# Base products of tiles 2 to 13: high and low weight parts interleaved in one SBUF tensor and multiplied by one 512-column matmul per chunk, with the low part added to x separately on the vector engine

A Trainium2 kernel in raw Bass, reviewed for correctness before it was run.

## The reference

~~~python
import numpy as np
import jax
import jax.numpy as jnp
def _softmax(x, axis=-1):
    return jax.nn.softmax(x, axis=axis)
def _gelu(x):
    return jax.nn.gelu(x, approximate=True)
def _silu(x):
    return jax.nn.silu(x)
def _sigmoid(x):
    return jax.nn.sigmoid(x)
def _layernorm(x, axis=-1, eps=1e-05):
    m = jnp.mean(x, axis=axis, keepdims=True)
    v = jnp.var(x, axis=axis, keepdims=True)
    return (x - m) / jnp.sqrt(v + eps)
def _scatter_add(tgt, idx, src, axis=0):
    return tgt.at[idx].add(src)
def _segment_sum(src, seg, n):
    return jax.ops.segment_sum(src, seg, n)
kernel_name = 'mk_cond_resid_d1_seqx_r8_9592f3'
def setup_inputs(seed: int=0):
    np.random.seed(seed)
    _w = jnp.asarray
    def _rec_inputs():
        import jax
        import jax.numpy as jnp
        _rk = jax.random.key(seed)
        x = -0.000125 + 0.9999 * jax.random.normal(jax.random.fold_in(_rk, 1), (64, 32, 512), jnp.float32)
        _lenS = 32 - jax.random.randint(jax.random.fold_in(_rk, 7), (64,), 0, max(1, 32 // 4) + 1, jnp.int32)
        _lenS2 = 32 - jax.random.randint(jax.random.fold_in(_rk, 8), (64,), 0, max(1, 32 // 4) + 1, jnp.int32)
        itok_B_0_7 = jax.random.randint(jax.random.fold_in(_rk, 11), (64,), 0, 8, jnp.int32)
        return (x, itok_B_0_7)
    x, itok_B_0_7 = _rec_inputs()
    def _L0_cond_setup():
        import jax, jax.numpy as jnp
        import numpy as np
        TOP_K = 2
        LANG_BIAS = 5.0
        SCALING = 32.0 / 16.0
        LANGUAGE_PAD_ID = -1
        key = jax.random.key(seed)
        ks = jax.random.split(key, 6)
        B, T, D, O, E, R = (4, 256, 512, 512, 8, 16)
        x = jax.random.normal(ks[0], (B, T, D), dtype=jnp.float32)
        language_ids = jax.random.randint(ks[1], (B,), 0, E).astype(jnp.int64)
        W = jax.random.normal(ks[2], (O, D), dtype=jnp.float32) * (1.0 / np.sqrt(D))
        Wr = jax.random.normal(ks[3], (E, D), dtype=jnp.float32) * (1.0 / np.sqrt(D))
        A = jax.random.normal(ks[4], (E, R, D), dtype=jnp.float32) * (1.0 / np.sqrt(D))
        Bm = jax.random.normal(ks[5], (O, R), dtype=jnp.float32) * 0.0
        Bm = jnp.broadcast_to(Bm, (E, O, R)) + jax.random.normal(ks[5], (E, O, R), dtype=jnp.float32) * 0.02
        return {'x': x, 'language_ids': language_ids, 'W': W, 'Wr': Wr, 'A': A, 'B': Bm}
    _L0_cond_all = _L0_cond_setup()
    _L0_cond_in = {k: v for k, v in _L0_cond_all.items() if k in ('W', 'Wr', 'A', 'B')}
    del _L0_cond_all
    return {'x': x, 'itok_B_0_7': itok_B_0_7, 'L0_cond_W': _L0_cond_in['W'], 'L0_cond_Wr': _L0_cond_in['Wr'], 'L0_cond_A': _L0_cond_in['A'], 'L0_cond_B': _L0_cond_in['B']}
def reference(x, itok_B_0_7, L0_cond_W, L0_cond_Wr, L0_cond_A, L0_cond_B):
    import jax
    import jax.numpy as jnp
    def _L0_cond_ref(x, language_ids, W, Wr, A, B):
        import jax, jax.numpy as jnp
        import numpy as np
        TOP_K = 2
        LANG_BIAS = 5.0
        SCALING = 32.0 / 16.0
        LANGUAGE_PAD_ID = -1
        base = jnp.einsum('btd,od->bto', x, W)
        E = Wr.shape[0]
        logits = jnp.einsum('btd,ed->bte', x.astype(jnp.float32), Wr.astype(jnp.float32))
        expert_targets = language_ids
        valid = expert_targets >= 0
        tgt = jnp.where(valid, expert_targets, 0)
        bias = jax.nn.one_hot(tgt, E, dtype=logits.dtype) * LANG_BIAS
        bias = jnp.where(valid[:, None], bias, 0.0)
        logits = logits + bias[:, None, :]
        topw, topi = jax.lax.top_k(logits, TOP_K)
        weights = jax.nn.softmax(topw, axis=-1)
        gates = jnp.sum(jax.nn.one_hot(topi, E, dtype=weights.dtype) * weights[..., None], axis=-2)
        gates = gates.astype(x.dtype)
        h = jnp.einsum('btd,erd->bter', x, A)
        lora_out = jnp.einsum('bter,bte,eor->bto', h, gates, B)
        return base + SCALING * lora_out
    x = x + _L0_cond_ref(x, itok_B_0_7, L0_cond_W, L0_cond_Wr, L0_cond_A, L0_cond_B)
    return x
_drawn_inputs = setup_inputs
def setup_inputs(seed=0):
    import zlib
    import numpy as np
    out = dict(_drawn_inputs(seed))
    spreads = {}
    factors = {'L0_cond_Wr': 5.002}
    for name, (base, spread) in spreads.items():
        noise = np.random.default_rng([zlib.crc32(name.encode()), seed]).standard_normal(out[name].shape)
        drawn = base * np.exp(spread * noise) if base else spread * noise
        out[name] = jnp.asarray(drawn.astype(out[name].dtype))
    for name, factor in factors.items():
        out[name] = (out[name] * factor).astype(out[name].dtype)
    return out
~~~

## The kernel before

This version passed the check below.

~~~python
import concourse.bass as bass
from concourse import mybir
from contextlib import ExitStack
FP32 = mybir.dt.float32
FP32R = mybir.dt.float32r
BF16 = mybir.dt.bfloat16
I32 = mybir.dt.int32
U32 = mybir.dt.uint32
ALU = mybir.AluOpType
ACT = mybir.ActivationFunctionType
P = 128
SEQS, SEQ_LEN, D = 64, 32, 512
O = 512
E, R = 8, 16
TOKENS = SEQS * SEQ_LEN
TILES = TOKENS // P
KC = D // P
BANK = 512
ER = E * R
BASE = O // 2
REST = O - BASE
HEADS = REST + ER + E
SLOTS = 3
LANG_BIAS = 5.0
SCALING = 2.0
WARM_UP = 7
WIDTH = HEADS + BASE
FIRST = (0, 1)
FIRST_X = len(FIRST) * P
IDS = 4
GROUPS = 4
GROUPED = GROUPS * SLOTS
def cond_resid_program(nc: bass.Bass, first: bass.AP, xT: bass.AP, x: bass.AP,
                       b: bass.AP, out: bass.AP):
    ctx = ExitStack()
    with ctx:
        def sb(name, shape, dt=FP32):
            return ctx.enter_context(nc.sbuf_tensor(name, shape, dt))
        def ps(name):
            return ctx.enter_context(nc.psum_tensor(name, [P, BANK], FP32))
        def sem(name):
            return ctx.enter_context(nc.semaphore(name))
        first_sb = sb("first_sb", [P, KC, FIRST_X + IDS + WIDTH])
        xT_sb = sb("xT_sb", [P, TILES - len(FIRST), KC * P])
        x_sb = sb("x_sb", [P, TILES, D])
        out_sb = sb("out_sb", [P, TILES, O])
        w_hi = sb("w_hi", [P, KC, WIDTH], FP32R)
        w_lo = sb("w_lo", [P, KC, WIDTH], FP32R)
        b_sb = sb("b_sb", [ER, O])
        b_hi = sb("b_hi", [ER, O], FP32R)
        b_lo = sb("b_lo", [ER, O], FP32R)
        expert = sb("expert", [P, E], I32)
        bias = sb("bias", [P, E])
        ident = sb("ident", [P, P])
        x_hi = sb("x_hi", [P, SLOTS, KC * P], FP32R)
        x_lo = sb("x_lo", [P, SLOTS, KC * P], FP32R)
        gh = [sb(f"gh{s}", [P, ER]) for s in range(SLOTS)]
        ghT_hi = [sb(f"ghT_hi{s}", [ER, P], FP32R) for s in range(SLOTS)]
        ghT_lo = [sb(f"ghT_lo{s}", [ER, P], FP32R) for s in range(SLOTS)]
        logits = sb("logits", [P, E])
        top = sb("top", [P, E])
        top_at = sb("top_at", [P, E], U32)
        top_atf = sb("top_atf", [P, 2])
        e2 = sb("e2", [P, 1])
        den = sb("den", [P, 1])
        rden = sb("rden", [P, 1])
        second = sb("second", [P, E])
        gate = sb("gate", [P, E])
        base_ps = [ps(f"base_ps{s}") for s in range(SLOTS)]
        heads_ps = [ps(f"heads_ps{s}") for s in range(SLOTS)]
        ghT_ps = ps("ghT_ps")
        warm_ps = ps("warm_ps")
        x_landed = sem("x_landed")
        xT_third = sem("xT_third")
        xT_group = sem("xT_group")
        x_group = sem("x_group")
        xT_last = sem("xT_last")
        x_last = sem("x_last")
        wh_landed = sem("wh_landed")
        wb_landed = sem("wb_landed")
        wb1_landed = sem("wb1_landed")
        chunk_landed = [sem(f"chunk_landed{k}") for k in range(1, KC)]
        b_landed = sem("b_landed")
        out_stored = sem("out_stored")
        ident_zeroed = sem("ident_zeroed")
        ident_made = sem("ident_made")
        expert_made = sem("expert_made")
        bias_made = sem("bias_made")
        wh_hi_made = sem("wh_hi_made")
        w_hi_made = sem("w_hi_made")
        w_lo_made = sem("w_lo_made")
        b_hi_made = sem("b_hi_made")
        b_lo_made = sem("b_lo_made")
        chunk_hi_made = sem("chunk_hi_made")
        chunk_lo_made = sem("chunk_lo_made")
        x_hi_made = sem("x_hi_made")
        x_lo_made = sem("x_lo_made")
        heads_done = sem("heads_done")
        base_done = sem("base_done")
        logits_made = sem("logits_made")
        top_made = sem("top_made")
        top_at_made = sem("top_at_made")
        top_atf_made = sem("top_atf_made")
        e2_made = sem("e2_made")
        den_made = sem("den_made")
        rden_made = sem("rden_made")
        second_made = sem("second_made")
        gate_made = sem("gate_made")
        gh_made = sem("gh_made")
        transposed = sem("transposed")
        ghT_hi_made = sem("ghT_hi_made")
        ghT_lo_made = sem("ghT_lo_made")
        lora_heads_done = sem("lora_heads_done")
        lora_base_done = sem("lora_base_done")
        heads_read = sem("heads_read")
        out_made = sem("out_made")
        last_x_placed = sem("last_x_placed")
        heads_cols, base_cols, all_cols = slice(0, HEADS), slice(HEADS, WIDTH), slice(0, WIDTH)
        chunks = [slice(k * P, (k + 1) * P) for k in range(KC)]
        first_x = [first_sb[:, k, 0:FIRST_X].rearrange("p (t c) -> p t c", c=P) for k in range(KC)]
        ids_at = FIRST_X
        ids_sb = first_sb[:, 0, ids_at:ids_at + 1].bitcast(I32)
        w_sb = first_sb[:, :, FIRST_X + IDS:]
        w = first[:, :, FIRST_X + IDS:]
        block = ctx.enter_context(nc.Block())
        @block.sync
        def _(sp):
            def load(dst, src, t, n, landed):
                sp.dma_start(dst[:, bass.ds(t, n), :], src[:, bass.ds(t, n), :]).then_inc(landed, 16)
            def store(t, n):
                sp.dma_start(out[:, bass.ds(t, n), :], out_sb[:, bass.ds(t, n), :]).then_inc(out_stored, 16)
            def load_xT(t, n, landed):
                load(xT_sb, xT, t - len(FIRST), n, landed)
            sp.dma_start(first_sb[:, 0, 0:FIRST_X + IDS], first[:, 0, 0:FIRST_X + IDS]).then_inc(x_landed, 16)
            sp.dma_start(w_sb[:, 0, base_cols], w[:, 0, base_cols]).then_inc(wb_landed, 16)
            sp.dma_start(w_sb[:, 1, base_cols], w[:, 1, base_cols]).then_inc(wb1_landed, 16)
            for k in range(2, KC):
                sp.dma_start(first_sb[:, k, :], first[:, k, :]).then_inc(chunk_landed[k - 1], 16)
            load_xT(2, 1, xT_third)
            sp.dma_start(b_sb[:, :], b).then_inc(b_landed, 16)
            load_xT(3, SLOTS, xT_group)
            load(x_sb, x, 0, SLOTS, x_group)
            with sp.Fori(0, GROUPS - 2) as g:
                sp.wait_ge(xT_group, 16 * g + 16)
                sp.wait_ge(x_group, 16 * g + 16)
                load_xT(SLOTS * g + 3 + SLOTS, SLOTS, xT_group)
                load(x_sb, x, SLOTS * g + SLOTS, SLOTS, x_group)
            sp.wait_ge(x_group, 16 * (GROUPS - 1))
            load(x_sb, x, GROUPED - SLOTS, SLOTS, x_group)
            load_xT(GROUPED, TILES - GROUPED, xT_last)
            load(x_sb, x, GROUPED, TILES - GROUPED, x_last)
            with sp.Fori(0, GROUPS) as g:
                sp.wait_ge(out_made, SLOTS * g + SLOTS)
                store(SLOTS * g, SLOTS)
            for t in range(GROUPED, TILES - 2):
                sp.wait_ge(out_made, t + 1)
                store(t, 1)
            for t in range(TILES - 2, TILES):
                sp.wait_ge(heads_read, t + 1)
                sp.dma_start(out[:, t, BASE:O], out_sb[:, t, BASE:O]).then_inc(out_stored, 16)
                sp.wait_ge(out_made, t + 1)
                sp.dma_start(out[:, t, 0:BASE], out_sb[:, t, 0:BASE]).then_inc(out_stored, 16)
            sp.wait_ge(out_stored, 16 * (GROUPS + TILES - 2 - GROUPED + 4))
        @block.gpsimd
        def _(pool):
            nc.gpsimd.memset(ident[:, :], 0.0).then_inc(ident_zeroed, 1)
            nc.gpsimd.iota(expert[:, :], pattern=[[1, E]], base=0, channel_multiplier=0).then_inc(expert_made, 1)
            pool.wait_ge(ident_zeroed, 1)
            nc.gpsimd.affine_select(out=ident[:, :], in_=ident[:, :], compare_op=ALU.not_equal, fill=1.0, base=0,
                                    pattern=[[-1, P]], channel_multiplier=1).then_inc(ident_made, 1)
            def x_lower(t, s):
                pool.wait_ge(x_hi_made, t - 1)
                nc.gpsimd.tensor_tensor(x_lo[:, s, :], xT_sb[:, t - len(FIRST), :], x_hi[:, s, :].bitcast(FP32),
                                        ALU.subtract).then_inc(x_lo_made, 1)
            def chunk_lower(k, tiles):
                nc.gpsimd.tensor_tensor(x_lo[:, tiles, chunks[k]], first_x[k][:, tiles, :],
                                        x_hi[:, tiles, chunks[k]].bitcast(FP32), ALU.subtract).then_inc(chunk_lo_made, 1)
            for k in range(KC):
                pool.wait_ge(chunk_hi_made, k + 1)
                if k == 1:
                    chunk_lower(k, slice(0, 1))
                    chunk_lower(k, slice(1, 2))
                else:
                    chunk_lower(k, slice(0, 2))
            pool.wait_ge(b_lo_made, 1)
            x_lower(2, 2)
            with pool.Fori(0, GROUPS) as g:
                for j in range(3, 3 + SLOTS):
                    x_lower(SLOTS * g + j, j % SLOTS)
            for t in range(3 + GROUPED, TILES):
                x_lower(t, t % SLOTS)
        @block.scalar
        def _(act):
            def chunk_upper(k):
                nc.scalar.activation(x_hi[:, 0:2, chunks[k]], first_x[k], ACT.Copy).then_inc(chunk_hi_made, 1)
            def w_upper(k, cols):
                nc.scalar.activation(w_hi[:, k, cols], w_sb[:, k, cols], ACT.Copy).then_inc(w_hi_made, 1)
            def x_upper(t, s, landed, count):
                act.wait_ge(landed, count)
                if not (isinstance(t, int) and t < SLOTS):
                    act.wait_ge(base_done, t - SLOTS + 1)
                nc.scalar.activation(x_hi[:, s, :], xT_sb[:, t - len(FIRST), :], ACT.Copy).then_inc(x_hi_made, 1)
            def ghT_upper(t, s, src=ghT_ps):
                act.wait_ge(transposed, t + 1)
                nc.scalar.activation(ghT_hi[s][:, :], src[:, 0:P], ACT.Copy).then_inc(ghT_hi_made, 1)
            def exponential(t):
                act.wait_ge(top_made, t + 1)
                nc.scalar.activation(e2[:, :], top[:, 0:1], ACT.Exp, scale=-1.0,
                                     bias=top[:, 1:2]).then_inc(e2_made, 1)
            act.dma_start(w_sb[:, 0, heads_cols], w[:, 0, heads_cols]).then_inc(wh_landed, 16)
            act.dma_start(first_sb[:, 1, 0:FIRST_X + IDS + HEADS],
                          first[:, 1, 0:FIRST_X + IDS + HEADS]).then_inc(chunk_landed[0], 16)
            act.wait_ge(x_landed, 16)
            chunk_upper(0)
            act.wait_ge(wb_landed, 16)
            w_upper(0, base_cols)
            for k in range(1, KC):
                act.wait_ge(chunk_landed[k - 1], 16)
                chunk_upper(k)
                if k == 1:
                    act.wait_ge(wb1_landed, 16)
                    w_upper(k, base_cols)
                else:
                    w_upper(k, all_cols)
            x_upper(2, 2, xT_third, 16)
            act.wait_ge(b_landed, 16)
            nc.scalar.activation(b_hi[:, :], b_sb[:, :], ACT.Copy).then_inc(b_hi_made, 1)
            exponential(0)
            def step(t, j, landed, count):
                x_upper(t + 1, (j + 1) % SLOTS, landed, count)
                ghT_upper(t - 1, (j - 1) % SLOTS)
                exponential(t)
            exponential(1)
            ghT_upper(0, 0)
            with act.Fori(0, GROUPS - 1) as g:
                for j in range(2, 2 + SLOTS):
                    step(SLOTS * g + j, j, xT_group, 16 * g + 16)
            for t in range(GROUPED - 1, TILES - 1):
                step(t, t, xT_last, 16)
            last = TILES - 1
            act.wait_ge(x_last, 16)
            act.wait_ge(out_made, last - SLOTS + 1)
            nc.scalar.activation(base_ps[last % SLOTS][:, 0:BASE], x_sb[:, last, 0:BASE],
                                 ACT.Copy).then_inc(last_x_placed, 1)
            exponential(last)
            ghT_upper(last - 1, (last - 1) % SLOTS)
            ghT_upper(last, last % SLOTS, warm_ps)
        @block.vector
        def _(dve):
            def ghT_lower(t, s, src=ghT_ps):
                dve.wait_ge(ghT_hi_made, t + 1)
                nc.vector.tensor_tensor(ghT_lo[s][:, :], src[:, 0:P], ghT_hi[s][:, :].bitcast(FP32),
                                        ALU.subtract).then_inc(ghT_lo_made, 1)
            def best_two(t, s):
                dve.wait_ge(heads_done, t + 1)
                nc.vector.tensor_tensor(logits[:, :], heads_ps[s][:, HEADS - E:HEADS], bias[:, :],
                                        ALU.add).then_inc(logits_made, 1)
                dve.wait_ge(bias_made, 1)
                dve.wait_ge(logits_made, t + 1)
                nc.vector.max(top[:, :], logits[:, :]).then_inc(top_made, 1)
                dve.wait_ge(bias_made, 1)
                dve.wait_ge(top_made, t + 1)
                nc.vector.max_index(top_at[:, :], top[:, :], logits[:, :]).then_inc(top_at_made, 1)
                dve.wait_ge(top_at_made, t + 1)
                nc.vector.tensor_copy(top_atf[:, :], top_at[:, 0:2]).then_inc(top_atf_made, 1)
                dve.wait_ge(e2_made, t + 1)
                nc.vector.tensor_scalar(den[:, :], e2[:, :], 1.0, 1.0 / SCALING, ALU.add, ALU.mult).then_inc(den_made, 1)
            def gates(t):
                dve.wait_ge(top_atf_made, t + 1)
                nc.vector.tensor_scalar(second[:, :], expert[:, :], top_atf[:, 1:2], e2[:, :],
                                        ALU.is_equal, ALU.mult).then_inc(second_made, 1)
                dve.wait_ge(den_made, t + 1)
                nc.vector.reciprocal(rden[:, :], den[:, :]).then_inc(rden_made, 1)
                dve.wait_ge(second_made, t + 1)
                nc.vector.scalar_tensor_tensor(gate[:, :], expert[:, :], top_atf[:, 0:1], second[:, :],
                                               ALU.is_equal, ALU.add).then_inc(gate_made, 1)
            def gated(t, s):
                dve.wait_ge(rden_made, t + 1)
                dve.wait_ge(gate_made, t + 1)
                nc.vector.scalar_tensor_tensor(
                    gh[s][:, :].rearrange("p (e r) -> p e r", r=R),
                    heads_ps[s][:, REST:REST + ER].rearrange("p (e r) -> p e r", r=R), rden[:, :],
                    gate[:, :].rearrange("p (e a) -> p e a", a=1).to_broadcast([P, E, R]),
                    ALU.mult, ALU.mult).then_inc(gh_made, 1)
            def out_rest(t, s, landed, count):
                dve.wait_ge(lora_heads_done, t + 1)
                dve.wait_ge(landed, count)
                nc.vector.tensor_tensor(out_sb[:, t, BASE:O], heads_ps[s][:, 0:REST], x_sb[:, t, BASE:O],
                                        ALU.add).then_inc(heads_read, 1)
            def out_base(t, s):
                dve.wait_ge(lora_base_done, t + 1)
                nc.vector.tensor_tensor(out_sb[:, t, 0:BASE], base_ps[s][:, 0:BASE], x_sb[:, t, 0:BASE],
                                        ALU.add).then_inc(out_made, 1)
            def step(t, j, landed, count):
                s, before = j % SLOTS, (j - 1) % SLOTS
                ghT_lower(t - 1, before)
                best_two(t, s)
                gates(t)
                gated(t, s)
                out_rest(t - 1, before, landed, count)
                out_base(t - 1, before)
            def w_lower(k, cols):
                nc.vector.tensor_tensor(w_lo[:, k, cols], w_sb[:, k, cols], w_hi[:, k, cols].bitcast(FP32),
                                        ALU.subtract).then_inc(w_lo_made, 1)
            def heads_upper(k):
                nc.vector.tensor_copy(w_hi[:, k, heads_cols], w_sb[:, k, heads_cols]).then_inc(wh_hi_made, 1)
            dve.wait_ge(wh_landed, 16)
            heads_upper(0)
            dve.wait_ge(wh_hi_made, 1)
            w_lower(0, heads_cols)
            dve.wait_ge(w_hi_made, 1)
            w_lower(0, base_cols)
            dve.wait_ge(expert_made, 1)
            dve.wait_ge(x_landed, 16)
            nc.vector.tensor_scalar(bias[:, :], expert[:, :], ids_sb, LANG_BIAS, ALU.is_equal,
                                    ALU.mult).then_inc(bias_made, 1)
            dve.wait_ge(chunk_landed[0], 16)
            heads_upper(1)
            dve.wait_ge(wh_hi_made, 2)
            w_lower(1, heads_cols)
            dve.wait_ge(w_hi_made, 2)
            w_lower(1, base_cols)
            for k in range(2, KC):
                dve.wait_ge(w_hi_made, k + 1)
                w_lower(k, heads_cols)
                w_lower(k, base_cols)
            dve.wait_ge(b_hi_made, 1)
            nc.vector.tensor_tensor(b_lo[:, :], b_sb[:, :], b_hi[:, :].bitcast(FP32),
                                    ALU.subtract).then_inc(b_lo_made, 1)
            best_two(0, 0)
            gates(0)
            gated(0, 0)
            best_two(1, 1)
            ghT_lower(0, 0)
            gates(1)
            gated(1, 1)
            out_rest(0, 0, x_group, 16)
            out_base(0, 0)
            step(2, 2, x_group, 16)
            step(3, 3, x_group, 16)
            with dve.Fori(1, GROUPS) as g:
                for j in range(1, 1 + SLOTS):
                    step(SLOTS * g + j, j, x_group, 16 * g + 16)
            for t in range(GROUPED + 1, TILES - 2):
                step(t, t, x_last, 16)
            t0, t1, t2 = range(TILES - 3, TILES)
            s0, s1, s2 = t0 % SLOTS, t1 % SLOTS, t2 % SLOTS
            ghT_lower(t0, s0)
            best_two(t1, s1)
            gates(t1)
            gated(t1, s1)
            out_rest(t0, s0, x_last, 16)
            out_base(t0, s0)
            best_two(t2, s2)
            ghT_lower(t1, s1)
            gates(t2)
            gated(t2, s2)
            out_rest(t1, s1, x_last, 16)
            out_base(t1, s1)
            ghT_lower(t2, s2, warm_ps)
            out_rest(t2, s2, x_last, 16)
            dve.wait_ge(lora_base_done, t2 + 1)
            nc.vector.tensor_copy(out_sb[:, t2, 0:BASE], base_ps[s2][:, 0:BASE]).then_inc(out_made, 1)
        @block.tensor
        def _(pe):
            def product(dst, s, cols, k, n, last_n=2):
                xs = x_lo if n == 2 else x_hi
                ws = w_lo if n == 1 else w_hi
                return nc.tensor.matmul(dst, xs[:, s, chunks[k]], ws[:, k, cols],
                                        start=(k == 0 and n == 0), stop=(k == KC - 1 and n == last_n))
            def heads_product(s, k, n, last_n=2):
                return product(heads_ps[s][:, 0:HEADS], s, heads_cols, k, n, last_n)
            def base_product(s, k, n):
                return product(base_ps[s][:, 0:BASE], s, base_cols, k, n)
            def heads(s, ks):
                for k in ks:
                    for n in range(3):
                        last = heads_product(s, k, n)
                return last
            def base(s, ks):
                for k in ks:
                    for n in range(3):
                        last = base_product(s, k, n)
                return last
            def base_onto_x(s, ks):
                for k in ks:
                    for n in range(3):
                        last = nc.tensor.matmul(base_ps[s][:, 0:BASE], (x_lo if n == 2 else x_hi)[:, s, chunks[k]],
                                                (w_lo if n == 1 else w_hi)[:, k, base_cols], start=False,
                                                stop=(k == KC - 1 and n == 2), skip_group_check=True)
                return last
            def transpose(t, s, dst=ghT_ps):
                pe.wait_ge(gh_made, t + 1)
                nc.tensor.transpose(dst[:, 0:P], gh[s][:, :], ident[:, :]).then_inc(transposed, 1)
            def lora(t, s, heads_done_only=False):
                halves = ((heads_ps[s][:, 0:REST], slice(BASE, O), lora_heads_done),
                          (base_ps[s][:, 0:BASE], slice(0, BASE), lora_base_done))
                pe.wait_ge(ghT_hi_made, t + 1)
                for bs in (b_hi, b_lo):
                    for dst, cols, _ in halves:
                        nc.tensor.matmul(dst, ghT_hi[s][:, :], bs[:, cols], start=False, stop=False,
                                         skip_group_check=True)
                pe.wait_ge(ghT_lo_made, t + 1)
                for dst, cols, done in halves:
                    last = nc.tensor.matmul(dst, ghT_lo[s][:, :], b_hi[:, cols], start=False, stop=True,
                                            skip_group_check=True)
                    if done is lora_heads_done or not heads_done_only:
                        last.then_inc(done, 1)
            def tile_ready(t):
                pe.wait_ge(x_hi_made, t - 1)
                pe.wait_ge(x_lo_made, t - 1)
                if not (isinstance(t, int) and t < SLOTS):
                    pe.wait_ge(out_made, t - SLOTS + 1)
            def step(t, j):
                s, before = j % SLOTS, (j - 1) % SLOTS
                tile_ready(t)
                heads(s, (0, 1, 2))
                transpose(t - 1, before)
                heads(s, (3,)).then_inc(heads_done, 1)
                base(s, (0, 1, 2))
                lora(t - 1, before)
                base(s, (3,)).then_inc(base_done, 1)
            ones = nc.const_aps.tensor(1.0, [P, P], BF16)
            ones_moving = nc.const_aps.tensor(1.0, [P, BANK], BF16)
            def warm(times):
                for _ in range(times):
                    nc.tensor.matmul(warm_ps[:, :], ones, ones_moving, start=True, stop=True)
            warm(WARM_UP)
            pe.wait_ge(x_landed, 16)
            pe.wait_ge(wh_landed, 16)
            nc.tensor.matmul(heads_ps[0][:, 0:HEADS], first_x[0][:, 0, :], w_sb[:, 0, heads_cols],
                             start=True, stop=False)
            pe.wait_ge(chunk_hi_made, 1)
            pe.wait_ge(wh_hi_made, 1)
            heads_product(1, 0, 0)
            pe.wait_ge(w_hi_made, 1)
            for t in FIRST:
                base_product(t, 0, 0)
            pe.wait_ge(chunk_lo_made, 1)
            for t in FIRST:
                base_product(t, 0, 2)
            heads_product(1, 0, 2)
            pe.wait_ge(w_lo_made, 1)
            heads_product(1, 0, 1)
            pe.wait_ge(w_lo_made, 2)
            for t in FIRST:
                base_product(t, 0, 1)
            for k in range(1, KC):
                pe.wait_ge(chunk_hi_made, k + 1)
                if k == 1:
                    pe.wait_ge(wh_hi_made, 2)
                else:
                    pe.wait_ge(w_hi_made, k + 1)
                for t in FIRST:
                    heads_product(t, k, 0)
                if k == 1:
                    pe.wait_ge(w_hi_made, 2)
                for t in FIRST:
                    base_product(t, k, 0)
                if k == 1:
                    for t in FIRST:
                        pe.wait_ge(chunk_lo_made, t + 2)
                        heads_product(t, 1, 2)
                        base_product(t, 1, 2)
                else:
                    pe.wait_ge(chunk_lo_made, k + 2)
                    for t in FIRST:
                        heads_product(t, k, 2, last_n=1)
                    if k < KC - 1:
                        for t in FIRST:
                            base_product(t, k, 2)
                pe.wait_ge(w_lo_made, 2 * k + 1)
                for t in FIRST:
                    last = heads_product(t, k, 1, last_n=1)
                    if k == KC - 1:
                        last.then_inc(heads_done, 1)
                pe.wait_ge(w_lo_made, 2 * k + 2)
                for t in FIRST:
                    base_product(t, k, 1)
                    if k == KC - 1:
                        base_product(t, k, 2).then_inc(base_done, 1)
            pe.wait_ge(x_hi_made, 1)
            for k in range(KC):
                for n in range(2):
                    heads_product(2, k, n)
            pe.wait_ge(x_lo_made, 1)
            heads_product(2, 0, 2)
            pe.wait_ge(ident_made, 1)
            transpose(0, 0)
            for k in range(1, KC):
                last = heads_product(2, k, 2)
            last.then_inc(heads_done, 1)
            base(2, (0, 1))
            pe.wait_ge(b_lo_made, 1)
            lora(0, 0)
            transpose(1, 1)
            base(2, (2, 3)).then_inc(base_done, 1)
            lora(1, 1)
            step(3, 3)
            with pe.Fori(0, GROUPS - 1) as g:
                for j in range(4, 4 + SLOTS):
                    step(SLOTS * g + j, j)
            for t in range(GROUPED + 1, TILES - 2):
                step(t, t)
            t0, t1, t2 = range(TILES - 3, TILES)
            s0, s1, s2 = t0 % SLOTS, t1 % SLOTS, t2 % SLOTS
            tile_ready(t1)
            heads(s1, (0, 1, 2))
            transpose(t0, s0)
            heads(s1, (3,)).then_inc(heads_done, 1)
            tile_ready(t2)
            heads(s2, (0, 1))
            lora(t0, s0)
            heads(s2, (2, 3)).then_inc(heads_done, 1)
            transpose(t1, s1)
            base(s1, range(KC)).then_inc(base_done, 1)
            pe.wait_ge(last_x_placed, 1)
            base_onto_x(s2, (0,))
            lora(t1, s1)
            transpose(t2, s2, warm_ps)
            base_onto_x(s2, (1, 2))
            lora(t2, s2, heads_done_only=True)
            base_onto_x(s2, (3,)).then_inc(lora_base_done, 1)
def kernel(x, itok_B_0_7, L0_cond_W, L0_cond_Wr, L0_cond_A, L0_cond_B):
    import numpy as np
    import concourse.bacc as bacc
    from concourse.bass_utils import run_bass_kernel_spmd
    x, W, Wr, A, B = (np.asarray(a) for a in (x, L0_cond_W, L0_cond_Wr, L0_cond_A, L0_cond_B))
    tokens = x.reshape(P, TILES, KC, P)
    weights = np.concatenate([W[BASE:], A.reshape(ER, D), Wr, W[:BASE]]).reshape(WIDTH, KC, P).transpose(2, 1, 0)
    xT = tokens.transpose(3, 1, 2, 0)
    ahead = len(FIRST)
    first_x = xT[:, :ahead].transpose(0, 2, 1, 3).reshape(P, KC, FIRST_X)
    ids = np.asarray(itok_B_0_7).astype(np.int32).reshape(SEQS).repeat(P // SEQS).view(np.float32)
    ids = np.broadcast_to(ids.reshape(P, 1, 1), (P, KC, IDS))
    arrays = {
        "in_first": np.concatenate([first_x, ids, weights], axis=2),
        "in_xT": np.ascontiguousarray(xT[:, ahead:]).reshape(P, TILES - ahead, KC * P),
        "in_x": np.ascontiguousarray(tokens).reshape(P, TILES, D),
        "in_b": np.ascontiguousarray(B.transpose(0, 2, 1)).reshape(ER, O),
    }
    nc = bacc.Bacc("TRN2", target_bir_lowering=False, num_devices=1)
    args = [nc.dram_tensor(name, a.shape, mybir.dt.from_np(a.dtype), kind="ExternalInput").ap()
            for name, a in arrays.items()]
    args.append(nc.dram_tensor("out", (P, TILES, O), FP32, kind="ExternalOutput").ap())
    cond_resid_program(nc, *args)
    r = run_bass_kernel_spmd(nc, [arrays], core_ids=[0])
    return r.results[0]["out"].reshape(SEQS, SEQ_LEN, O)
~~~

## The change

The split-precision base product needs `x_hi` against both `w_hi` and `w_lo`. Holding both parts in one tensor, `w_parts`, lets a single 512-column matmul use the `x_hi` stationary once per chunk, instead of two 256-column matmuls that each load it. The high sums accumulate in the first half of the `base_ps` bank and the `x_hi`·`w_lo` sums in the unused second half. The vector engine adds the second half to x early, in `low_onto_x`, and adds the first half after the LoRA products, in `out_base_apart`.

~~~diff
--- before.py
+++ after.py
@@ -43,10 +43,10 @@
         first_sb = sb("first_sb", [P, KC, FIRST_X + IDS + WIDTH])
         xT_sb = sb("xT_sb", [P, TILES - len(FIRST), KC * P])
         x_sb = sb("x_sb", [P, TILES, D])
         out_sb = sb("out_sb", [P, TILES, O])
-        w_hi = sb("w_hi", [P, KC, WIDTH], FP32R)
-        w_lo = sb("w_lo", [P, KC, WIDTH], FP32R)
+        w_parts = sb("w_parts", [P, KC, 2, WIDTH], FP32R)
+        w_hi, w_lo = w_parts[:, :, 0, :], w_parts[:, :, 1, :]
         b_sb = sb("b_sb", [ER, O])
         b_hi = sb("b_hi", [ER, O], FP32R)
         b_lo = sb("b_lo", [ER, O], FP32R)
         expert = sb("expert", [P, E], I32)
@@ -113,8 +113,9 @@
         lora_heads_done = sem("lora_heads_done")
         lora_base_done = sem("lora_base_done")
         heads_read = sem("heads_read")
         out_made = sem("out_made")
+        low_added = sem("low_added")
         last_x_placed = sem("last_x_placed")
         heads_cols, base_cols, all_cols = slice(0, HEADS), slice(HEADS, WIDTH), slice(0, WIDTH)
         chunks = [slice(k * P, (k + 1) * P) for k in range(KC)]
         first_x = [first_sb[:, k, 0:FIRST_X].rearrange("p (t c) -> p t c", c=P) for k in range(KC)]
@@ -290,16 +291,31 @@
             def out_base(t, s):
                 dve.wait_ge(lora_base_done, t + 1)
                 nc.vector.tensor_tensor(out_sb[:, t, 0:BASE], base_ps[s][:, 0:BASE], x_sb[:, t, 0:BASE],
                                         ALU.add).then_inc(out_made, 1)
-            def step(t, j, landed, count):
+            def low_onto_x(t, s, landed, count):
+                dve.wait_ge(base_done, t + 1)
+                dve.wait_ge(landed, count)
+                nc.vector.tensor_tensor(out_sb[:, t, 0:BASE], base_ps[s][:, BASE:2 * BASE], x_sb[:, t, 0:BASE],
+                                        ALU.add).then_inc(low_added, 1)
+            def out_base_apart(t, s):
+                dve.wait_ge(low_added, t - len(FIRST) + 1)
+                dve.wait_ge(lora_base_done, t + 1)
+                nc.vector.tensor_tensor(out_sb[:, t, 0:BASE], base_ps[s][:, 0:BASE], out_sb[:, t, 0:BASE],
+                                        ALU.add).then_inc(out_made, 1)
+            def step(t, j, landed, count, first=False):
                 s, before = j % SLOTS, (j - 1) % SLOTS
                 ghT_lower(t - 1, before)
                 best_two(t, s)
                 gates(t)
                 gated(t, s)
-                out_rest(t - 1, before, landed, count)
-                out_base(t - 1, before)
+                if first:
+                    out_rest(t - 1, before, landed, count)
+                    out_base(t - 1, before)
+                else:
+                    low_onto_x(t - 1, before, landed, count)
+                    out_rest(t - 1, before, landed, count)
+                    out_base_apart(t - 1, before)
             def w_lower(k, cols):
                 nc.vector.tensor_tensor(w_lo[:, k, cols], w_sb[:, k, cols], w_hi[:, k, cols].bitcast(FP32),
                                         ALU.subtract).then_inc(w_lo_made, 1)
             def heads_upper(k):
@@ -335,9 +351,9 @@
             gates(1)
             gated(1, 1)
             out_rest(0, 0, x_group, 16)
             out_base(0, 0)
-            step(2, 2, x_group, 16)
+            step(2, 2, x_group, 16, first=True)
             step(3, 3, x_group, 16)
             with dve.Fori(1, GROUPS) as g:
                 for j in range(1, 1 + SLOTS):
                     step(SLOTS * g + j, j, x_group, 16 * g + 16)
@@ -348,10 +364,11 @@
             ghT_lower(t0, s0)
             best_two(t1, s1)
             gates(t1)
             gated(t1, s1)
+            low_onto_x(t0, s0, x_last, 16)
             out_rest(t0, s0, x_last, 16)
-            out_base(t0, s0)
+            out_base_apart(t0, s0)
             best_two(t2, s2)
             ghT_lower(t1, s1)
             gates(t2)
             gated(t2, s2)
@@ -362,17 +379,18 @@
             dve.wait_ge(lora_base_done, t2 + 1)
             nc.vector.tensor_copy(out_sb[:, t2, 0:BASE], base_ps[s2][:, 0:BASE]).then_inc(out_made, 1)
         @block.tensor
         def _(pe):
-            def product(dst, s, cols, k, n, last_n=2):
+            def product(dst, s, cols, k, n, last_n=2, first_n=0):
                 xs = x_lo if n == 2 else x_hi
                 ws = w_lo if n == 1 else w_hi
                 return nc.tensor.matmul(dst, xs[:, s, chunks[k]], ws[:, k, cols],
-                                        start=(k == 0 and n == 0), stop=(k == KC - 1 and n == last_n))
+                                        start=(k == 0 and n == first_n), stop=(k == KC - 1 and n == last_n),
+                                        skip_group_check=first_n == 2)
             def heads_product(s, k, n, last_n=2):
                 return product(heads_ps[s][:, 0:HEADS], s, heads_cols, k, n, last_n)
-            def base_product(s, k, n):
-                return product(base_ps[s][:, 0:BASE], s, base_cols, k, n)
+            def base_product(s, k, n, first_n=0):
+                return product(base_ps[s][:, 0:BASE], s, base_cols, k, n, first_n=first_n)
             def heads(s, ks):
                 for k in ks:
                     for n in range(3):
                         last = heads_product(s, k, n)
@@ -380,8 +398,15 @@
             def base(s, ks):
                 for k in ks:
                     for n in range(3):
                         last = base_product(s, k, n)
+                return last
+            def base_apart(s, ks):
+                for k in ks:
+                    base_product(s, k, 2, first_n=2)
+                    last = nc.tensor.matmul(
+                        base_ps[s][:, 0:2 * BASE].rearrange("p (a n) -> p a n", n=BASE), x_hi[:, s, chunks[k]],
+                        w_parts[:, k, :, base_cols], start=False, stop=(k == KC - 1), skip_group_check=True)
                 return last
             def base_onto_x(s, ks):
                 for k in ks:
                     for n in range(3):
@@ -416,11 +441,11 @@
                 tile_ready(t)
                 heads(s, (0, 1, 2))
                 transpose(t - 1, before)
                 heads(s, (3,)).then_inc(heads_done, 1)
-                base(s, (0, 1, 2))
+                base_apart(s, (0, 1, 2))
                 lora(t - 1, before)
-                base(s, (3,)).then_inc(base_done, 1)
+                base_apart(s, (3,)).then_inc(base_done, 1)
             ones = nc.const_aps.tensor(1.0, [P, P], BF16)
             ones_moving = nc.const_aps.tensor(1.0, [P, BANK], BF16)
             def warm(times):
                 for _ in range(times):
@@ -489,13 +514,13 @@
             transpose(0, 0)
             for k in range(1, KC):
                 last = heads_product(2, k, 2)
             last.then_inc(heads_done, 1)
-            base(2, (0, 1))
+            base_apart(2, (0, 1))
             pe.wait_ge(b_lo_made, 1)
             lora(0, 0)
             transpose(1, 1)
-            base(2, (2, 3)).then_inc(base_done, 1)
+            base_apart(2, (2, 3)).then_inc(base_done, 1)
             lora(1, 1)
             step(3, 3)
             with pe.Fori(0, GROUPS - 1) as g:
                 for j in range(4, 4 + SLOTS):
~~~

## The check

The check is the build for the chip, then a run in the instruction-level simulator with its race detector on. The run must end, and the outputs must be finite and agree with the reference within bounds. The ways it can end:

A. it passes
B. a data race: two accesses to the same memory (SBUF, PSUM or DRAM) that nothing orders, a PSUM bank conflict among them
C. a semaphore race: a wait that different increments can meet, or an increment or clear that is not ordered with a wait and can change what the wait sees
D. deadlock or hang: instructions wait on each other for ever, whether the build finds the cycle, the simulator stops, or the run times out
E. NaN or inf turns up in an output or on the way
F. wrong values: finite, but they differ from the reference by more than the check allows
G. a read of memory that was never written or still holds another tile's data, or an access out of bounds
H. the build refuses the kernel: no space, an operand or instruction that the hardware rules do not allow, or a check of the builder such as low-precision accumulation
I. the chip stops the program with an error

## The review, before the run

**PSUM bank `base_ps[s]` (least trust).** Each `ps(name)` is `[P, BANK]` fp32, 2 KiB per partition, so both halves of `base_ps[s]` lie in one bank. There is now a new reader in the middle of the bank's life. `low_onto_x(t - 1, ...)` reads `base_ps[s][:, BASE:2 * BASE]` after only `dve.wait_ge(base_done, t + 1)` and the x load. The PE writes the same bank again in `lora(t - 1, before)`, which puts three matmuls into `base_ps[s][:, 0:BASE]`.

What could order these two accesses:
- `lora(t-1)` waits for `ghT_hi_made` and `ghT_lo_made` at t. The DVE raises the latter in `ghT_lower(t - 1, before)`, the first instruction of its step, well before `low_onto_x`. The PE therefore does not wait for the read.
- `low_onto_x(t-1)` waits for `base_done` ≥ t, which the PE raised at the end of its previous step. It does not wait for `lora_base_done`; only the later `out_base_apart` does.
- `low_added` is waited on only by the DVE.

Nothing orders the read and the writes in either direction. The first case is tile 2. In PE `step(3, 3)`, `heads_done` reaches 4, then `base_apart(s, (0, 1, 2))` and `lora(2, 2)` run. On the DVE, the same `heads_done` releases `best_two(3)`, `gates`, `gated` and then `low_onto_x(2)`.

Rough timing from that release: at one warm cycle per column, the three chunks take 3 × 768 columns, about 0.96 µs. The six LoRA matmuls then take about 0.64 µs. The DVE runs about nine small instructions, roughly 1 µs, then a 256-column PSUM read of about 0.4 µs. The two windows overlap. The pattern recurs for every tile from 2 to 13.

The columns are disjoint, but the Trainium skill's PSUM page says a TensorE write and a VectorE access to one bank and quadrant collide even at disjoint columns. A detector that compares only bytes would let this through.

The version before kept the bank rule everywhere. `gated` finished before `gh_made` let the LoRA chain start. `out_rest` and `out_base` waited for `lora_heads_done` and `lora_base_done`. ACT and DVE reads of `ghT_ps` were chained by `ghT_hi_made`.

**Written bits: safe.** `base_product(s, 0, 2, first_n=2)` has `start=True` on columns 0:256. By the PSUM page this clears the bits of the whole bank. The first wide matmul then adds in 0:256 and overwrites 256:512; later chunks add in both. LoRA adds in 0:256. For tile 15, bank 0 still has its bits set from tile 12, so `base_onto_x` adds onto the x that ACT placed.

**Tile coverage: consistent.** PE uses `base_apart` for tile 2 and for `step` tiles 3 to 13. DVE uses plain `out_base` for 0, 1 (`first=True`) and 14, and the split form for 2 to 13. Tile 15 uses the copy.

**Counts: safe.** Tile t makes `low_added` equal t−1, and `out_base_apart` waits for t−1. `base_done` is t+1 after tile t. The x waits match: tile 3g+j−1 needs group g, `16 * g + 16`; tiles 12 and 13 use `x_last`.

**Deadlock: none found.** `base_done` ≥ t precedes `heads_done` ≥ t+1 in PE order, and the DVE has already waited for the latter.

**Bank reuse: safe.** `tile_ready` waits for `out_made` ≥ t−2, and `out_base_apart` raises it after both reads in DVE order.

**SBUF: safe.** `out_sb[:, t, 0:BASE]` is written, then read and rewritten, with the `low_added` wait between. Stores wait for `out_made`. `w_parts` takes the same 20.7 KB per partition as the two old tensors.

**Shapes and rules: safe.** Moving and output patterns are both [128, 2, 256], 512 columns and exactly one bank. Each DVE add has one PSUM input. `skip_group_check` covers the mixed group.

**Numerics: safe.** The same three products are summed, in another order.

A 0.16, B 0.75, C 0.01, D 0.01, E 0.01, F 0.02, G 0.01, H 0.02, I 0.01
Forecast: B

## The result

The version failed with a data race.

~~~text
PsumBankConflict: PSUM bank conflict (core 0): DVE READ(base_ps2) and the earlier PE WRITE(base_ps2) both use PSUM bank 2, partitions 0-31, and nothing orders them: the earlier instruction is PE instruction #112 and engine DVE is only synchronized with PE instructions through #100. Two engines may not access one 2048-byte PSUM bank within the same 32-partition quadrant at the same time, reads included and whether or not their bytes overlap (here partitions 0-127 on PE and 0-127 on DVE): the bank is one single-ported RAM per partition and the hardware does not arbitrate. On trn2 the NEFF runs to completion and NRT reports TRAINIUM_NC_ERROR_TYPE_PSUM_COLLISION (NRT_EXEC_COMPLETED_WITH_ERR, code 1004), a colliding read can return corrupted data and a colliding Activation or DVE write is mostly dropped; measured for every pairing of a PE write, an Activation read or write and a DVE read or write in one block, clean across quadrants and across banks. Order the two with a semaphore wait, or put them on different banks. (neuron-cc's scheduler fences such pairs, in a pass concourse does not run; Tile serializes the accesses to each PSUM bank.)
Prior Instruction I-874 :  PE Matmult out=[dt.float32@base_ps2_set:[[512, 128], [1, 256]]] in=[dt.float32r@b_hi_set:[[512, 128], [1, 256]], dt.float32r@ghT_lo2_set:[[128, 128], [1, 128]]] start_tensor_calc=False stop_tensor_calc=True tile_size=(128, 128) tile_position=(0, 0)  update:S[lora_base_done]++1
Current Instruction I-447 : DVE TensorTensor wait:S[x_group]>=16 out=[dt.float32@out_sb_set+1024:[[8192, 128], [1, 256]]] in=[dt.float32@base_ps2_set+256:[[512, 128], [1, 256]], dt.float32@x_sb_set+1024:[[8192, 128], [1, 256]]] op=AluOpType.add  update:S[low_added]++1
~~~

## The repair

A later version passed the same check. Against the failing version:

~~~diff
--- before.py
+++ after.py
@@ -47,8 +47,8 @@
         w_parts = sb("w_parts", [P, KC, 2, WIDTH], FP32R)
         w_hi, w_lo = w_parts[:, :, 0, :], w_parts[:, :, 1, :]
         b_sb = sb("b_sb", [ER, O])
-        b_hi = sb("b_hi", [ER, O], FP32R)
-        b_lo = sb("b_lo", [ER, O], FP32R)
+        b_parts = sb("b_parts", [ER, 2, O], FP32R)
+        b_hi, b_lo = b_parts[:, 0, :], b_parts[:, 1, :]
         expert = sb("expert", [P, E], I32)
         bias = sb("bias", [P, E])
         ident = sb("ident", [P, P])
@@ -293,13 +293,12 @@
                 nc.vector.tensor_tensor(out_sb[:, t, 0:BASE], base_ps[s][:, 0:BASE], x_sb[:, t, 0:BASE],
                                         ALU.add).then_inc(out_made, 1)
             def low_onto_x(t, s, landed, count):
-                dve.wait_ge(base_done, t + 1)
+                dve.wait_ge(lora_base_done, t + 1)
                 dve.wait_ge(landed, count)
                 nc.vector.tensor_tensor(out_sb[:, t, 0:BASE], base_ps[s][:, BASE:2 * BASE], x_sb[:, t, 0:BASE],
                                         ALU.add).then_inc(low_added, 1)
             def out_base_apart(t, s):
                 dve.wait_ge(low_added, t - len(FIRST) + 1)
-                dve.wait_ge(lora_base_done, t + 1)
                 nc.vector.tensor_tensor(out_sb[:, t, 0:BASE], base_ps[s][:, 0:BASE], out_sb[:, t, 0:BASE],
                                         ALU.add).then_inc(out_made, 1)
             def step(t, j, landed, count, first=False):
@@ -312,8 +311,8 @@
                     out_rest(t - 1, before, landed, count)
                     out_base(t - 1, before)
                 else:
+                    out_rest(t - 1, before, landed, count)
                     low_onto_x(t - 1, before, landed, count)
-                    out_rest(t - 1, before, landed, count)
                     out_base_apart(t - 1, before)
             def w_lower(k, cols):
                 nc.vector.tensor_tensor(w_lo[:, k, cols], w_sb[:, k, cols], w_hi[:, k, cols].bitcast(FP32),
@@ -365,8 +364,8 @@
             best_two(t1, s1)
             gates(t1)
             gated(t1, s1)
+            out_rest(t0, s0, x_last, 16)
             low_onto_x(t0, s0, x_last, 16)
-            out_rest(t0, s0, x_last, 16)
             out_base_apart(t0, s0)
             best_two(t2, s2)
             ghT_lower(t1, s1)
@@ -417,14 +416,17 @@
             def transpose(t, s, dst=ghT_ps):
                 pe.wait_ge(gh_made, t + 1)
                 nc.tensor.transpose(dst[:, 0:P], gh[s][:, :], ident[:, :]).then_inc(transposed, 1)
-            def lora(t, s, heads_done_only=False):
+            def lora(t, s, heads_done_only=False, apart=False):
                 halves = ((heads_ps[s][:, 0:REST], slice(BASE, O), lora_heads_done),
                           (base_ps[s][:, 0:BASE], slice(0, BASE), lora_base_done))
                 pe.wait_ge(ghT_hi_made, t + 1)
                 for bs in (b_hi, b_lo):
-                    for dst, cols, _ in halves:
+                    for dst, cols, _ in halves[:1] if apart else halves:
                         nc.tensor.matmul(dst, ghT_hi[s][:, :], bs[:, cols], start=False, stop=False,
                                          skip_group_check=True)
+                if apart:
+                    nc.tensor.matmul(base_ps[s][:, 0:2 * BASE].rearrange("p (a n) -> p a n", n=BASE), ghT_hi[s][:, :],
+                                     b_parts[:, :, 0:BASE], start=False, stop=False, skip_group_check=True)
                 pe.wait_ge(ghT_lo_made, t + 1)
                 for dst, cols, done in halves:
                     last = nc.tensor.matmul(dst, ghT_lo[s][:, :], b_hi[:, cols], start=False, stop=True,
@@ -443,7 +445,7 @@
                 transpose(t - 1, before)
                 heads(s, (3,)).then_inc(heads_done, 1)
                 base_apart(s, (0, 1, 2))
-                lora(t - 1, before)
+                lora(t - 1, before, apart=True)
                 base_apart(s, (3,)).then_inc(base_done, 1)
             ones = nc.const_aps.tensor(1.0, [P, P], BF16)
             ones_moving = nc.const_aps.tensor(1.0, [P, BANK], BF16)
@@ -535,7 +537,7 @@
             heads(s1, (3,)).then_inc(heads_done, 1)
             tile_ready(t2)
             heads(s2, (0, 1))
-            lora(t0, s0)
+            lora(t0, s0, apart=True)
             heads(s2, (2, 3)).then_inc(heads_done, 1)
             transpose(t1, s1)
             base(s1, range(KC)).then_inc(base_done, 1)
~~~

## Which parts matter

Each of these was run through the same check:

- only the part of the repair at lines 50 to 51 (from `b_hi = sb("b_hi", [ER, O], FP32R)`) of the failing version: failed with a data race, as before
- only the part of the repair at lines 296 to 302 (from `dve.wait_ge(base_done, t + 1)`) of the failing version: passed the check
- only the part of the repair at lines 315 to 316 (from `low_onto_x(t - 1, before, landed, count)`) of the failing version: failed with a data race, as before
- only the part of the repair at lines 368 to 420 (from `low_onto_x(t0, s0, x_last, 16)`) of the failing version: failed with a data race, as before

## Why

**The fault.** Each `base_ps[s]` is one 2 KiB bank: `ps(name)` allocates `[P, BANK]` fp32. The change gave its halves different readers, but not different banks. `low_onto_x` reads `base_ps[s][:, BASE:2 * BASE]` after

`dve.wait_ge(base_done, t + 1)`

and the wait for x. In that bank it covers the tile's base products and not its LoRA products. After it the PE writes `base_ps[s][:, 0:BASE]` three more times, in `lora(t - 1, before)` of its next step. The bytes differ and the bank is the same.

**The instructions in the message.** The DVE output is `out_sb_set+1024`, and 1024 / 512 is tile 2. The input is `base_ps2_set+256`, and the wait is `S[x_group]>=16`. This is `low_onto_x(2, 2, ...)` in the DVE's `step(3, 3, x_group, 16)`, before its loop. The PE write uses `ghT_lo2` and `b_hi` and updates `lora_base_done`. It is the last matmul of `lora(2, 2)` in the PE's `step(3, 3)`.

**The order of events.**
1. The DVE's step runs `ghT_lower(2, 2)` first. Once ACT has made `ghT_hi`, this gives `lora(2, 2)` its last input.
2. The PE's last `heads` matmul raises `heads_done` to 4. `best_two(3, 0)` waits for that, and it is the latest PE point the DVE has seen.
3. The PE goes on with `base_apart(s, (0, 1, 2))`, six matmuls, and `lora`, six more. Twelve matmuls after #100 is #112, the two numbers in the message if matmuls alone are counted between them.
4. The DVE reaches `low_onto_x`. Its `base_done` wait names an older PE point, so #101 to #112 are unordered with the read.

In the other direction, `lora` waits only for `ghT_hi_made` and `ghT_lo_made`, both available before the read. `low_added` is awaited only by the DVE.

**What removes it.** The part at lines 296 to 302 passed alone. It makes `low_onto_x` wait for `lora_base_done`, whose increment sits on the last LoRA write to the bank. PE order puts that tile's base products before it, so `base_done` is no longer needed. `out_base_apart` can drop its own `lora_base_done` wait because it still waits for `low_added`. The next PE writes to the bank are held by `tile_ready`, which waits for `out_made`. Both sides are ordered, so this is a cure. Its price is that the low half can no longer be read before LoRA ends.

**What does not.**
- Lines 315 to 316 alone put `out_rest` first and still raced. `out_rest` waits for `lora_heads_done`, raised by the matmul just before the last base write, so that write stays unordered.
- Lines 50 to 51 only store `b_hi` and `b_lo` in one tensor, and still raced alone.
- Lines 368 to 420 alone still raced. The reorder in them concerns tile 13, not tile 2.
- The rest, the `apart=True` LoRA product of 512 columns, was not run alone and is not needed for the pass. It adds `b_lo` sums to the second half, so the low read then has to come after that product for its data too.

**Not settled.** The message names one pair. The code has the same gap for tiles 3 to 13, but no message names them. Sending the low sums to a bank of their own was not run, and all eight banks are already allocated. No run shows the speed of any version.

## On a chip

Yes, whenever the two accesses overlap in time: the Trainium skill's PSUM page reports a TensorE write against a VectorE read in one bank and quadrant as a collision even at disjoint columns, with status 1004 and mostly wrong data for the reader. The tool message also gives code 1004 and says that a colliding read can return corrupted data. No chip run is shown, so whether they overlap in this kernel is not known.

## The review in hindsight

The review named the fault and the right letter. The deciding step was to ask what orders the new read against later PE writes to the same bank, in both directions: `lora(t-1)` needs only `ghT_hi_made` and `ghT_lo_made`, and `low_onto_x` "does not wait for `lora_base_done`". It also gave tile 2 as the first case, which the tool confirmed, and treated disjoint columns as no defence.

Its timing is weaker. "at one warm cycle per column" is assumed for fp32r operands, for which no page gives a rate, and the "roughly 1 µs" for nine DVE instructions leaves out the wait for `e2_made` from ACT. So "The two windows overlap" was not established. The forecast did not need it: the missing order was enough, and the message reports exactly that.

## What to carry to other kernels

When a change packs a second result into the free half of a PSUM bank, check order by bank and quadrant rather than by column. A semaphore that says one half is final does not by itself make it readable while TensorE still has writes to come in the other half that do not wait for the read. Check that the read is ordered after the last matmul that touches the bank before the next reuse, for example by a wait on its increment, or that the remaining writes wait for the read, and check that the reuse waits for the read. A wait on the matmul just before that last one leaves the last one unordered; the version with the reorder at lines 315 to 316 alone still raced, though its message is not printed.
